# A change to a kernel

A Trainium2 kernel in raw Bass. Each change is traced through the code before it is run; then its result is given, and at the end why.

## The inputs

From the reference program:

~~~python
kernel_name = 'mk_perceiver_d1_seqx_r8_52bae2'
~~~

The reference program's inputs, by name, type and shape:

~~~text
x: float32 [64, 32, 256]
ctx_2048: float32 [64, 257, 256]
L0_xattn_wq: float32 [256, 256]
L0_xattn_bq: float32 [256]
L0_xattn_wkv: float32 [512, 256]
L0_xattn_bkv: float32 [512]
L0_xattn_wp: float32 [256, 256]
L0_xattn_bp: float32 [256]
L0_attn_Wq: float32 [256, 2048]
L0_attn_bq: float32 [2048]
L0_attn_Wk: float32 [256, 512]
L0_attn_bk: float32 [512]
L0_attn_Wv: float32 [256, 512]
L0_attn_bv: float32 [512]
L0_attn_Wo: float32 [2048, 256]
L0_attn_bo: float32 [256]
L0_ffn_gate_w: float32 [32, 256]
L0_ffn_Wg: float32 [32, 256, 96]
L0_ffn_Wu: float32 [32, 256, 96]
L0_ffn_Wd: float32 [32, 96, 256]
L0_ffn_cWg: float32 [16, 256, 128]
L0_ffn_cWu: float32 [16, 256, 128]
L0_ffn_cWd: float32 [16, 128, 256]
~~~

## The kernel

This version passes the check below. Parts that the changes do not touch are left out, as marked.

~~~python
import concourse.bass as bass
from concourse import mybir
from contextlib import ExitStack
F32 = mybir.dt.float32
F32R = mybir.dt.float32r
ALU = mybir.AluOpType
ACT = mybir.ActivationFunctionType
AX = mybir.AxisListType.X
P = 128
D = 256
DC = D // P
NB, NQ, NK = 64, 32, 257
T = NB * NQ
NT = T // P
BT = P // NQ
XH, XD = 16, 16
RB = XH // 4
RW = D // RB
KP = NK + 1
SH, SD, KV = 16, 128, 4
SG = SH // KV
GT = 4
GW = GT * P
NG = NT // GT
NE, EI = 32, 96
# ... lines 26 to 37 left out
def f32(ap):
    return ap.bitcast(F32)
class Steps:
    def __init__(self, eng, sem):
        self.eng, self.sem, self.base, self.n = eng, sem, 0, 0
    def begin(self, i, per_round, before=0):
# ... lines 44 to 50 left out
def program(nc, t, out):
    vlast_dram = nc.dram_tensor("vlast_scratch", (NB, D), F32, kind="Internal").ap()
    ctx = ExitStack()
    with ctx:
        X = ctx.enter_context(nc.sbuf_tensor("resid", [P, NT, D], F32))
        otok = ctx.enter_context(nc.sbuf_tensor("otok", [P, NT, D], F32))
        wpT_h = ctx.enter_context(nc.sbuf_tensor("wpT_h", [P, DC, D], F32R))
        wpT_l = ctx.enter_context(nc.sbuf_tensor("wpT_l", [P, DC, D], F32R))
# ... lines 59 to 62 left out
        ps = ctx.enter_context(nc.psum_tensor("ps", [P, 8, 512], F32))
# ... lines 64 to 80 left out
        last = nc.vector.bn_stats(stats[:, j, :], X[:, g * GT + j, :])
    steps.then(last)
    for j in range(GT):
        last = nc.vector.bn_aggr(mv[:, g * GT + j, :], stats[:, j, :])
# ... lines 85 to 88 left out
        last = nc.vector.tensor_scalar(xn[:, j, :], X[:, n, :], mv[:, n, 0:1], rstd[:, n:n + 1], ALU.subtract, ALU.mult)
# ... lines 90 to 101 left out
class CrossFirst:
    def __init__(self, nc, t, ctx):
        sb = lambda n, s, d=F32: ctx.enter_context(nc.sbuf_tensor(n, s, d))
        sem = lambda n: ctx.enter_context(nc.semaphore(n))
# ... lines 106 to 111 left out
        self.bv_b = sb("bv_bc", [P, D])
# ... lines 113 to 116 left out
        self.ctx_loaded = [sem(f"ctx_loaded{b}") for b in range(BT)]
        self.b_loaded = sem("bias_loaded")
        self.mask_step, self.ones_ready = sem("mask_step"), sem("ones_ready")
    def load(self, sp):
        sp.dma_start(self.wraw[:, :, :], self.t["wkvT"].rearrange("(c p) o -> p c o", p=P)).then_inc(self.w_loaded, 16)
        sp.dma_start(self.bk[:, :], self.t["xbk"]).then_inc(self.b_loaded, 16)
        sp.dma_start(self.bv_b[:, :], self.t["xbv"].partition_broadcast(P)).then_inc(self.b_loaded, 16)
# ... lines 124 to 126 left out
    def prepare(self, pool):
# ... lines 128 to 131 left out
        nc.gpsimd.affine_select(out=mask, in_=mask, compare_op=ALU.is_ge, fill=0.0, base=0,
                                pattern=[[-XD, 8], [0, NQ]], channel_multiplier=1).then_inc(self.mask_step, 1)
        pool.wait_ge(self.mask_step, 2)
        nc.gpsimd.affine_select(out=mask, in_=mask, compare_op=ALU.is_ge, fill=0.0, base=XD - 1,
                                pattern=[[XD, 8], [0, NQ]], channel_multiplier=-1).then_inc(self.mask_step, 1)
# ... lines 137 to 141 left out
        nc.gpsimd.tensor_tensor(self.wkv_l[:, :, :], self.wraw[:, :, :], f32(hi), ALU.subtract).then_inc(self.w_split, 1)
class SelfWeights:
    COLS = (SH + 2 * KV) * SD
    CHUNK = COLS // 4
    def __init__(self, nc, t, ctx):
        self.nc, self.t = nc, t
        self.parts = [ctx.enter_context(nc.sbuf_tensor(f"sWqkv_{x}", [P, DC, self.COLS], F32R)) for x in ("hi", "lo")]
# ... lines 149 to 152 left out
    def load(self, sp, raw):
        for n in range(4):
            if n >= 2:
                sp.wait_ge(self.split_done, n - 1)
            cols = slice(n * self.CHUNK, (n + 1) * self.CHUNK)
            sp.dma_start(raw[:, n % 2], self.t["sWqkv"][:, cols].rearrange("(c p) n -> p c n", p=P)).then_inc(self.loaded[n % 2], 16)
    def split(self, pool, raw, ones):
        for n in range(4):
            hi, lo = (w[:, :, n * self.CHUNK:(n + 1) * self.CHUNK] for w in self.parts)
# ... lines 162 to 165 left out
            self.nc.gpsimd.tensor_tensor(lo, raw[:, n % 2], f32(hi), ALU.subtract).then_inc(self.split_done, 1)
def phase_queries(nc, t, X, wpT_h, wpT_l, ident, mv, rstd, ps, qT, vlast_dram, first, self_w):
    ctx = ExitStack()
    with ctx:
        sb = lambda n, s, d=F32: ctx.enter_context(nc.sbuf_tensor(n, s, d))
        sem = lambda n: ctx.enter_context(nc.semaphore(n))
# ... lines 172 to 183 left out
        bv_b = sb("bv_b", [P, D])
# ... lines 185 to 213 left out
        def _(sp):
            sp.dma_start(wraw[:, 0], t["xwq"].rearrange("(c p) i -> p c i", p=P)).then_inc(w_loaded[0], 16)
            for g in range(NG):
                sp.dma_start(X[:, g * GT:(g + 1) * GT, :],
                             t["x"][g * GW:(g + 1) * GW, :].rearrange("(n p) d -> p n d", p=P)).then_inc(x_loaded[g], 16)
# ... lines 219 to 236 left out
        def _(act):
            nc.scalar.preload_act_table(ACT.Sqrt)
            act.dma_start(bq_b[:, :], t["xbq"].partition_broadcast(P)).then_inc(b_loaded, 16)
            act.dma_start(bv_b[:, :], t["xbv"].partition_broadcast(P)).then_inc(b_loaded, 16)
            act.dma_start(clast[:, :, :], t["clast"].rearrange("(c p) b -> p c b", p=P)).then_inc(v_loaded, 16)
            act.dma_start(wv32[:, :, :], t["wvT"].rearrange("(c p) o -> p c o", p=P)).then_inc(v_loaded, 16)
            def weight_hi(w):
                act.wait_ge(w_turned, w + 1)
                act.activation((wqT_h, wpT_h)[w][:, :, :], ps[:, 6, :].rearrange("p (c o) -> p c o", c=DC), ACT.Copy).then_inc(w_hi, 1)
# ... lines 246 to 249 left out
            def queries_hi(g):
                act.wait_ge(q_turned, g + 1)
                act.activation(qT[0][:, :, g * GW:(g + 1) * GW], ps[:, 4:6, :], ACT.Copy, scale=float(XD) ** -0.5).then_inc(q_copied, 1)
# ... lines 253 to 280 left out
        def _(dve):
            steps = Steps(dve, dve_step)
            def weight(w):
                amax, scale, rscale = wamax[:, w, :], wscale[:, w, :], wrs[:, w, :]
                rows = lambda a: a.unsqueeze(2).broadcast_to([P, DC, D])
# ... lines 286 to 292 left out
                nc.vector.tensor_tensor(wdeq[:, w], wints[:, w], rows(scale), ALU.mult).then_inc(w_deq, 1)
            def weight_lo(w):
                dve.wait_ge(w_hi, w + 1)
                lo, hi = ((wqT_l, wqT_h), (wpT_l, wpT_h))[w]
                nc.vector.tensor_tensor(lo[:, :, :], ps[:, 6, :].rearrange("p (c o) -> p c o", c=DC), f32(hi[:, :, :]),
                                        ALU.subtract).then_inc(w_split, 1)
            def last_values():
                dve.wait_ge(vlast_mm, 1)
                nc.vector.tensor_tensor(vlast[:, :], ps[0:NB, 7, 0:D], bv_b[0:NB, :], ALU.add).then_inc(vlast_ready, 1)
            def statistics(g):
# ... lines 303 to 305 left out
                nc.vector.tensor_scalar(rstd[:, tiles], mv[:, tiles, 1], EPS, None, ALU.add).then_inc(var_ready, 1)
# ... lines 307 to 326 left out
            for g in range(NG):
# ... lines 328 to 339 left out
                cols = slice(g * GW, (g + 1) * GW)
                nc.vector.scalar_tensor_tensor(out=qT[1][:, :, cols], in0=ps[:, 4:6, :], scalar=float(XD) ** -0.5,
                                               in1=f32(qT[0][:, :, cols]), op0=ALU.mult, op1=ALU.subtract).then_inc(q_split, 1)
# ... lines 343 to 382 left out
THREE = ((0, 0), (0, 1), (1, 0))
def phase_cross(nc, t, X, otok, so, ps, qT, ident, vlast_dram, first):
    ctx = ExitStack()
    with ctx:
        sb = lambda n, s, d=F32: ctx.enter_context(nc.sbuf_tensor(n, s, d))
        sem = lambda n: ctx.enter_context(nc.semaphore(n))
        wkv_h, wkv_l, craw, mask, ctx_loaded = first.wkv_h, first.wkv_l, first.craw, first.mask, first.ctx_loaded
        bk, bv_b = first.bk, first.bv_b
# ... lines 391 to 401 left out
        amax, scale, rs = sb("amax_o", [P, 1]), sb("scale_o", [P, 1]), sb("rs_o", [P, 1])
        rounded = sb("rounded_o", [P, D])
        probs = sb("probs", [P, RB, KP])
# ... lines 405 to 409 left out
        vl_loaded = [sem(f"vl_loaded{b}") for b in range(BT)]
# ... lines 411 to 415 left out
        p_turned, pT_dve, pT_act = sem("p_turned"), sem("pT_dve"), sem("pT_act")
        rinv_ready, o_mm, o_ready, last_ready = sem("rinv_ready"), sem("o_mm"), sem("o_ready"), sem("last_ready")
# ... lines 418 to 427 left out
        def _(sp):
            for b in range(BT):
                sp.dma_start(vl[:, b, :], vlast_dram[b].partition_broadcast(P)).then_inc(vl_loaded[b], 16)
            with sp.Fori(0, NT - 1) as it:
                for b in range(BT):
                    sp.wait_ge(ctx_split, it * BT + b + 1)
                    sp.dma_start(craw[:, b], t["ctxT"][bass.ds(it * BT + BT + b, 1)].rearrange("a (c p) k -> p (a c) k", p=P)) \
                        .then_inc(ctx_loaded[b], 16)
                    sp.wait_ge(last_ready, it * BT + b + 1)
# ... lines 437 to 439 left out
        def _(pool):
# ... lines 441 to 443 left out
            def prepare(n, slot):
                u = slot % 2
                pool.wait_ge(ctx_hi, n + 1)
                nc.gpsimd.tensor_tensor(cl[:, u, :, 0:NK], craw[:, slot], f32(ch[:, u, :, 0:NK]), ALU.subtract).then_inc(ctx_split, 1)
# ... lines 448 to 452 left out
            def last_key(n, it, b):
# ... lines 454 to 456 left out
                nc.gpsimd.tensor_tensor(last_part[:, b % 2], vl[:, b, :].rearrange("p (r d) -> p r d", r=RB),
                                        probs[:, :, NK - 1:NK].broadcast_to([P, RB, RW]), ALU.mult).then_inc(last_ready, 1)
            def one(it, b, more):
                last_key(it * BT + b, it, b)
                if b == 0:
                    x = X[:, bass.ds(it, 1), :].rearrange("p n d -> p (n d)")
                    nc.gpsimd.tensor_tensor(x, x, first.bp_b[:, :], ALU.add).then_inc(bp_added, 1)
                if more == 2:
                    pool.wait_ge(s_mm, (it * BT + b + 1) * RB)
                    prepare(it * BT + b + 2, (b + 2) % BT)
# ... lines 467 to 471 left out
        def _(act):
            act.wait_ge(first.b_loaded, 48)
            def context_hi(n, slot, loads):
                act.wait_ge(ctx_loaded[slot], loads * 16)
                act.activation(ch[:, slot % 2, :, 0:NK], craw[:, slot], ACT.Copy).then_inc(ctx_hi, 1)
# ... lines 477 to 480 left out
            def exps(n, u):
                for r in range(RB):
                    act.wait_ge(nmax_ready, n * 2 + r // 2 + 1)
                    act.activation(probs[:, r, 0:NK], ps[:, r, 0:NK], ACT.Exp, bias=nmax[:, u, r:r + 1],
                                   accum_out=rsum[:, u, r:r + 1]).then_inc(exp_done, 1)
            def one(it, b, more):
                n = it * BT + b
                if more >= 2:
                    act.wait_ge(v_mm, n + 1)
                    context_hi(n + 2, (b + 2) % BT, it + 1 + (b + 2) // BT)
                if more >= 1:
                    keys_hi(n + 1, (b + 1) % 2)
                act.wait_ge(p_turned, n * 2 + 2)
                act.activation(pT[:, 1, :], ps[:, 5, :], ACT.Copy).then_inc(pT_act, 1)
# ... lines 495 to 503 left out
        def _(dve):
            dve.wait_ge(first.b_loaded, 48)
            def keys_lo(n, u):
                for c in range(DC):
                    dve.wait_ge(k_hi, n * DC + c + 1)
                    nc.vector.scalar_tensor_tensor(out=kl[:, u, c, :], in0=ps[:, 4 + c, 0:KP], scalar=bk[:, c:c + 1],
                                                   in1=f32(kh[:, u, c, :]), op0=ALU.add, op1=ALU.subtract).then_inc(k_split, 1)
            def values(n, u):
                dve.wait_ge(v_mm, n + 1)
                nc.vector.tensor_tensor(v[:, u], ps[:, 6, :].rearrange("p (k d) -> p k d", k=2),
                                        bv_b[:, :].unsqueeze(1).broadcast_to([P, 2, D]), ALU.add).then_inc(v_ready, 1)
# ... lines 515 to 519 left out
            def quantise(tile, step):
                if step:
                    dve.wait_ge(quant_step, tile * 5 + step)
                else:
                    dve.wait_ge(o_stored, tile * BT + BT)
# ... lines 525 to 528 left out
                elif step == 2:
                    ins = nc.vector.tensor_scalar(scale[:, :], amax[:, :], 1.0 / QMAX, 1e-8, ALU.mult, ALU.max)
                elif step == 3:
                    ins = nc.vector.reciprocal(rs[:, :], scale[:, :])
                else:
                    ins = nc.vector.tensor_scalar(rounded[:, :], otile[:, :], rs[:, :], ROUND, ALU.mult, ALU.add)
# ... lines 535 to 538 left out
            def one(it, b, more, before):
                n, u = it * BT + b, b % 2
# ... lines 541 to 550 left out
                dve.wait_ge(p_turned, n * 2 + 1)
# ... lines 552 to 559 left out
                dve.wait_ge(o_mm, n + 1)
                dve.wait_ge(last_ready, n + 1)
                nc.vector.tensor_tensor(osum[:, :], ps[:, 7, 0:D], last_part[:, u].rearrange("p r d -> p (r d)"), ALU.add).then_inc(o_ready, 1)
                dve.wait_ge(rinv_ready, n + 1)
                dve.wait_ge(o_ready, n + 1 + O_CREDIT)
                for h in range(4):
                    rows = slice(h * NQ, (h + 1) * NQ)
                    dst = otile[b * NQ:(b + 1) * NQ, :].rearrange("p (r h d) -> p r h d", r=RB, h=4)[:, :, h, :]
                    src = osum[rows, :].rearrange("p (r h d) -> p r h d", r=RB, h=4)[:, :, h, :]
                    last = nc.vector.tensor_tensor(dst, src, rinv[rows, u, :].unsqueeze(2).broadcast_to([NQ, RB, XD]), ALU.mult)
# ... lines 570 to 573 left out
            for b in range(BT):
                one(0, b, 2, None)
            with dve.Fori(0, NT - 2) as before:
                for b in range(BT):
                    one(before + 1, b, 2, before)
            for b in range(BT):
                one(NT - 1, b, min(2, BT - 1 - b), NT - 2)
# ... lines 581 to 583 left out
        def _(pe):
# ... lines 585 to 587 left out
            def keys(n, u):
                pe.wait_ge(ctx_split, n + 1)
                for o in range(DC):
                    for m, (c, (i, j)) in enumerate((c, x) for c in range(DC) for x in THREE):
# ... lines 592 to 594 left out
            def values(n, u):
                for kb in range(2):
                    for m, (c, (i, j)) in enumerate((c, x) for c in range(DC) for x in THREE):
# ... lines 598 to 600 left out
            def scores(n, u):
                pe.wait_ge(k_split, (n + 1) * DC)
                pe.wait_ge(q_masked, n + 1)
                for r in range(RB):
                    rows = slice(r % 2 * 4, r % 2 * 4 + 4)
                    for m, (i, j) in enumerate(THREE):
                        last = nc.tensor.matmul(ps[:, r, 0:KP], q2[i][:, u, r // 2, rows, :].rearrange("p h n -> p (h n)"),
                                                k2[j][:, u, r // 2, :], start=m == 0, stop=m == 2)
                    last.then_inc(s_mm, 1)
            def one(it, b, more):
                n, u = it * BT + b, b % 2
# ... lines 612 to 616 left out
                for kb in range(2):
                    if more >= 1:
                        pe.wait_ge(k_split, (n + 1) * DC + kb + 1)
                    for r in range(RB):
                        last = nc.tensor.transpose(ps[:, 4 + kb, r * P:(r + 1) * P], probs[:, r, kb * P:(kb + 1) * P], ident[:, :])
                    last.then_inc(p_turned, 1)
                if more >= 1:
                    scores(n + 1, 1 - u)
# ... lines 625 to 629 left out
                for r in range(RB):
                    cols = slice(r * RW, (r + 1) * RW)
                    for kb in range(2):
                        last = nc.tensor.matmul(ps[:, 7, cols], pT[:, kb, r * P:(r + 1) * P], v[:, u, kb, cols],
                                                start=kb == 0, stop=kb == 1)
                last.then_inc(o_mm, 1)
            keys(0, 0)
            values(0, 0)
            scores(0, 0)
            rounds(pe, one)
def phase_project(nc, t, X, otok, so, wpT_h, wpT_l, ident, mv, rstd, ps, xT, W, x_h, x_l):
    HH = SH // 2
    ctx = ExitStack()
    with ctx:
        sb = lambda n, s, d=F32: ctx.enter_context(nc.sbuf_tensor(n, s, d))
        sem = lambda n: ctx.enter_context(nc.semaphore(n))
# ... lines 646 to 650 left out
        intsT = sb("intsT_p", [P, DC, GW], F32R)
# ... lines 652 to 659 left out
        x_hi, x_split = sem("x_hi"), sem("x_split")
# ... lines 661 to 665 left out
        def _(sp):
            for n in range(2):
                sp.dma_start(wraw[:, n], t["sWo"][n * HH * SD:(n + 1) * HH * SD, :].rearrange("(h p) o -> p h o", p=P)).then_inc(w_loaded[n], 16)
            sp.dma_start(bo_b[:, :], t["sbo"].partition_broadcast(P)).then_inc(b_loaded, 16)
        @block.gpsimd
        def _(pool):
            nc.gpsimd.memset(shift[:, :], -ROUND).then_inc(shift_ready, 1)
            pool.wait_ge(b_loaded, 16)
            for n in range(2):
                hi, lo = (half(w, n) for w in W["o"])
                pool.wait_ge(w_hi, n + 1)
                nc.gpsimd.tensor_tensor(lo, wraw[:, n], f32(hi), ALU.subtract).then_inc(w_split, 1)
            for g in range(NG):
                x = X[:, g * GT:(g + 1) * GT, :]
                pool.wait_ge(xn_ready, g + 1)
                nc.gpsimd.tensor_tensor(x, x, bo_b[:, :].unsqueeze(1).broadcast_to([P, GT, D]), ALU.add).then_inc(bias_added, 1)
                if g == 1:
                    pool.wait_ge(x_hi, 1)
                    nc.gpsimd.tensor_tensor(x_l[:, :, :], xT[:, :, 0:GW], f32(x_h[:, :, :]), ALU.subtract).then_inc(x_split, 1)
        @block.scalar
        def _(act):
# ... lines 687 to 689 left out
            def weights_hi(n):
                act.wait_ge(w_loaded[n], 16)
                act.activation(half(W["o"][0], n), wraw[:, n], ACT.Copy).then_inc(w_hi, 1)
# ... lines 693 to 696 left out
            for g in range(NG):
                tiles = slice(g * GT, (g + 1) * GT)
# ... lines 699 to 706 left out
                act.activation(xT[:, :, g * GW:(g + 1) * GW], ps[:, bank:bank + 2, :], ACT.Copy).then_inc(xn_copied, 1)
                if g == 1:
                    act.activation(x_h[:, :, :], xT[:, :, 0:GW], ACT.Copy).then_inc(x_hi, 1)
        @block.vector
        def _(dve):
            steps = Steps(dve, dve_step)
            for g in range(NG):
                tiles = slice(g * GT, (g + 1) * GT)
                dve.wait_ge(y_mm, g + 1)
                for j in range(GT):
                    n = g * GT + j
                    last = nc.vector.scalar_tensor_tensor(out=X[:, n, :], in0=ps[:, 2 + j // 2, j % 2 * D:(j % 2 + 1) * D],
                                                          scalar=so[:, n:n + 1], in1=X[:, n, :], op0=ALU.mult, op1=ALU.add)
# ... lines 720 to 722 left out
                nc.vector.tensor_scalar(rstd[:, tiles], mv[:, tiles, 1], EPS, None, ALU.add).then_inc(var_ready, 1)
# ... lines 724 to 748 left out
                    turn_ints(g + 2)
def phase_self(nc, t, X, otok, so, wpT_h, wpT_l, ident, mv, rstd, ps, self_w):
    with ExitStack() as outer:
        sb = lambda n, s, d=F32: outer.enter_context(nc.sbuf_tensor(n, s, d))
        W = dict(self_w.W, o=[sb(f"sWo_{x}", [P, SH, D], F32R) for x in ("hi", "lo")])
        xT = sb("xT_self", [P, DC, T])
        x_h, x_l = sb("x_h", [P, DC, GW], F32R), sb("x_l", [P, DC, GW], F32R)
        phase_project(nc, t, X, otok, so, wpT_h, wpT_l, ident, mv, rstd, ps, xT, W, x_h, x_l)
        phase_attend(nc, t, X, ident, mv, ps, xT, W, x_h, x_l)
def phase_attend(nc, t, X, ident, mv, ps, xT, W, x_h, x_l):
    GB = GW // NQ
    NPROJ = GT + KV * (SG + 1)
    O_BANK = (4, 2, 3, 5)
    ctx = ExitStack()
    with ctx:
        sb = lambda n, s, d=F32: ctx.enter_context(nc.sbuf_tensor(n, s, d))
        sem = lambda n: ctx.enter_context(nc.semaphore(n))
# ... lines 766 to 787 stand in the diff
        Y_CREDIT = 2
        def proj_index(kv, j):
            return kv * (SG + 1) + j + (GT if kv else 0)
        def value_index(j):
            return SG + 1 + j
        ON_ACT = [proj_index(kv, j) for kv in range(KV) for j in range(0, SG + 1, 2)]
        def copies(n):
            on_act = sum(m < n for m in ON_ACT)
            return on_act, n - on_act
        def by_batch(a):
            return a.rearrange("p (b n) -> p b n", b=GB)
        def groups(eng, one):
            one(0, None, True, False)
            with eng.Fori(0, NG - 2) as i:
                one(i + 1, i, False, False)
            one(NG - 1, NG - 2, False, True)
        def following(g, kv):
            return (g, kv + 1) if kv + 1 < KV else (g + 1, 0)
        @block.sync
        def _(sp):
            sp.dma_start(bq[:, :], t["sbq"]).then_inc(b_loaded, 16)
            sp.dma_start(bk[:, :], t["sbk"]).then_inc(b_loaded, 16)
            sp.dma_start(bv_b[:, :], t["sbv"].partition_broadcast(P)).then_inc(b_loaded, 16)
        @block.gpsimd
# ... lines 812 to 825 stand in the diff
            def project_copy(g, kv, j):
                if j % 2 == 0:
                    n = proj_index(kv, j)
# ... lines 829 to 854 stand in the diff
            def project_copy(g, kv, j):
                if j % 2:
                    n = proj_index(kv, j)
                    dve.wait_ge(proj_mm, g * NPROJ + n + 1)
# ... lines 859 to 867 stand in the diff
                    x = X[:, bass.ds(g * GT + 2 * half, 2), :].rearrange("p n d -> p (n d)")
                    nc.vector.tensor_tensor(x, x, ps[:, 6 + half, :], ALU.add).then_inc(y_added, 1)
            def one(g, before, first, last_group):
                for kv in range(KV):
                    n = g * KV + kv + 1
                    more = not (last_group and kv == KV - 1)
                    scores = ps[:, 4, :].rearrange("p (b k) -> p b k", b=GB)
# ... lines 875 to 881 stand in the diff
                            project_copy(*following(g, kv), j)
                    dve.wait_ge(s_exp, n)
                    nc.vector.tensor_reduce(psum_[:, :], probs[:, :, :], AX, ALU.add).then_inc(s_sum, 1)
                    dve.wait_ge(s_sum, n)
                    nc.vector.reciprocal(pinv[:, :], psum_[:, :]).then_inc(s_inv, 1)
                    dve.wait_ge(s_inv, n)
                    nc.vector.tensor_tensor(probs[:, :, :], probs[:, :, :], pinv[:, :].unsqueeze(2).broadcast_to([P, GB, NQ]),
                                            ALU.mult).then_inc(probs_ready, 1)
# ... lines 890 to 901 stand in the diff
                        add_output(before, KV - 1)
                    if last_group and kv:
                        dve.wait_ge(y_added, (NG - 1) * KV * 2 + Y_CREDIT)
                        group_stats(nc, steps, X, stats, mv, kv - 1)
                    for j in range(GT):
                        dve.wait_ge(o_hi, (g * KV + kv) * GT + j + 1)
                        dst = o_l[:, :, j * P:(j + 1) * P].rearrange("p h (b n) -> p b h n", b=BT)
                        hi = f32(o_h[:, :, j * P:(j + 1) * P]).rearrange("p h (b n) -> p b h n", b=BT)
                        nc.vector.tensor_tensor(dst, ps[:, O_BANK[j], :].rearrange("p (b h n) -> p b h n", b=BT, h=SG), hi,
                                                ALU.subtract).then_inc(o_split, 1)
                    if kv == KV - 1 and not last_group:
# ... lines 913 to 919 stand in the diff
            groups(dve, one)
            add_output(NG - 1, KV - 1)
        @block.tensor
        def _(pe):
            x2, o2 = (x_h, x_l), (o_h, o_l)
            def copied(g, n):
                on_act, on_dve = copies(n + 1)
                if n in ON_ACT:
                    pe.wait_ge(proj_act, g * copies(NPROJ)[0] + on_act)
                else:
                    pe.wait_ge(proj_dve, g * copies(NPROJ)[1] + on_dve)
            def bank_free(g, n):
                if n >= 2:
                    copied(g, n - 2)
            def project(g, kv):
                if kv == 0 and not (isinstance(g, int) and g == 0):
                    pe.wait_ge(x_split, g)
                for j in range(SG + 1):
                    n = proj_index(kv, j)
                    bank_free(g, n)
                    w, col = (W["q"], (kv * SG + j) * SD) if j < SG else (W["k"], kv * SD)
                    for m, (c, (a, b)) in enumerate((c, x) for c in range(DC) for x in THREE):
                        last = nc.tensor.matmul(ps[:, n % 2, :], w[a][:, c, col:col + SD], x2[b][:, c, :],
                                                start=m == 0, stop=m == 3 * DC - 1)
                    last.then_inc(proj_mm, 1)
            def values(g):
                for j in range(GT):
                    n = value_index(j)
                    bank_free(g, n)
                    for m, (c, (a, b)) in enumerate((c, x) for c in range(DC) for x in THREE):
                        last = nc.tensor.matmul(ps[:, n % 2, :], x2[a][:, c, j * P:(j + 1) * P], W["v"][b][:, c, :],
                                                start=m == 0, stop=m == 3 * DC - 1)
                    last.then_inc(proj_mm, 1)
            def score(g, kv):
                copied(g, proj_index(kv, SG - 1))
                copied(g, proj_index(kv, SG))
                for b in range(GB):
                    cols = slice(b * NQ, min(b * NQ + P, GW))
                    last = nc.tensor.matmul(ps[:, 4, cols], q[:, b].rearrange("p h n -> p (h n)"), k[:, cols], start=True, stop=True)
                last.then_inc(s_mm, 1)
            def project_output(g, kv):
                for j in range(GT):
                    if j % 2 == 0:
                        pe.wait_ge(y_added, (g * KV + kv) * 2 + j // 2 + 1)
                    for m, (h, (a, b)) in enumerate((h, x) for h in range(SG) for x in THREE):
# ... lines 965 to 967 left out
                        last.then_inc(y_mm, 1)
            def one(g, before, first, last_group):
                for kv in range(KV):
                    n = g * KV + kv
                    more = not (last_group and kv == KV - 1)
                    start = first and kv == 0
                    if more:
                        project(*following(g, kv))
                    if not start:
                        pe.wait_ge(o_split, n * GT)
                    if not more:
                        project_output(g, kv - 1)
                    pe.wait_ge(probs_ready, n + 1)
                    for j in range(GT):
                        last = nc.tensor.transpose(ps[:, 5, j * P:(j + 1) * P],
                                                   probs[:, j * BT:(j + 1) * BT, :].rearrange("p b k -> p (b k)"), ident[:, :])
                    last.then_inc(p_turned, 1)
                    if kv and more:
# ... lines 986 to 996 stand in the diff
                        pe.wait_ge(o_split, n * GT + 1)
                        score(*following(g, kv))
            project(0, 0)
            values(0)
            score(0, 0)
            groups(pe, one)
            pe.wait_ge(o_split, NG * KV * GT)
            project_output(NG - 1, KV - 1)
class ExpertWeights:
    SHAPES = {"g": [P, DC, BW], "u": [P, DC, BW], "d": [P, SB, D]}
    def __init__(self, nc, t, ctx):
        sb = lambda n, s, d=F32: ctx.enter_context(nc.sbuf_tensor(n, s, d))
        self.nc, self.t = nc, t
        self.raw = {n: sb(f"raw_{n}", s) for n, s in self.SHAPES.items()}
        self.hi = {n: sb(f"hi_{n}", [s[0], 2, *s[1:]], F32R) for n, s in self.SHAPES.items()}
        self.lo = {n: sb(f"lo_{n}", [s[0], 2, *s[1:]], F32R) for n, s in self.SHAPES.items()}
        self.ones = sb("ones", [P, 1])
        self.loaded, self.hi_done, self.split_done, self.ones_ready = (ctx.enter_context(nc.semaphore(n)) for n in (
# ... lines 1015 to 1020 left out
    def split(self, pool, k, slot):
        pool.wait_ge(self.loaded, (k + 1) * 16 * len(self.SHAPES))
        for n in self.SHAPES:
            r = self.raw[n][:, :, :]
            one = self.ones[:, :].unsqueeze(2).broadcast_to(list(r.shape))
            self.nc.gpsimd.tensor_tensor(self.hi[n][:, slot], r, one, ALU.mult).then_inc(self.hi_done, 1)
        pool.wait_ge(self.hi_done, (k + 1) * len(self.SHAPES))
        for n in self.lo:
            last = self.nc.gpsimd.tensor_tensor(self.lo[n][:, slot], self.raw[n][:, :, :], f32(self.hi[n][:, slot]), ALU.subtract)
# ... lines 1030 to 1032 left out
        sb = lambda n, s, d=F32: outer.enter_context(nc.sbuf_tensor(n, s, d))
# ... lines 1034 to 1038 left out
def phase_route(nc, t, X, ident, mv, rstd, ps, x_h, x_l, cw, weights):
    TOP = 4
    ctx = ExitStack()
    with ctx:
        sb = lambda n, s, d=F32: ctx.enter_context(nc.sbuf_tensor(n, s, d))
        sem = lambda n: ctx.enter_context(nc.semaphore(n))
# ... lines 1045 to 1048 left out
        x32 = sb("x32", [P, 2, DC, GW])
# ... lines 1050 to 1058 left out
        shifted, expd, soft, weight = (sb(n, [P, NT, NE]) for n in ("shift_r", "expd", "soft", "weight"))
# ... lines 1060 to 1064 left out
        xn_ready, xn_turned, x_hi, x_split = sem("xn_ready"), sem("xn_turned"), sem("x_hi"), sem("x_split")
# ... lines 1066 to 1082 left out
        def _(act):
            for n, tiles in enumerate((slice(0, NT - GT), slice(NT - GT, NT))):
                act.wait_ge(var_ready, n + 1)
                act.activation(std[:, tiles], rstd[:, tiles], ACT.Sqrt).then_inc(std_ready, 1)
            for g in range(NG):
                bank = g % 2 * 2
                act.wait_ge(xn_turned, g + 1)
                act.activation(x_h[:, :, g * GW:(g + 1) * GW], ps[:, bank:bank + 2, :], ACT.Copy).then_inc(x_hi, 1)
                if g >= 2:
                    act.wait_ge(l_mm, g - 1)
                act.activation(x32[:, g % 2], ps[:, bank:bank + 2, :], ACT.Copy).then_inc(x_copied, 1)
            act.wait_ge(shift_ready, 1)
            act.activation(expd[:, :, :], shifted[:, :, :], ACT.Exp).then_inc(exp_ready, 1)
            act.wait_ge(weight_ready, 1)
            for g in range(NG):
                tiles = slice(g * GT, (g + 1) * GT)
                act.activation(by_unit[:, tiles].rearrange("p n e u -> p (n e) u"),
                               weight[:, tiles, :].rearrange("p n e -> p (n e)").unsqueeze(2).broadcast_to([P, GT * NE, EP]),
                               ACT.Copy).then_inc(by_unit_ready, 1)
            for g in range(NG):
                act.wait_ge(cw_turned, g + 1)
                act.activation(cw[:, 0, g * GW:(g + 1) * GW], ps[:, g, :], ACT.Copy).then_inc(cw_act, 1)
        @block.vector
        def _(dve):
            steps = Steps(dve, dve_step)
            def split(g):
                dve.wait_ge(x_copied, g + 1)
                cols, bank = slice(g * GW, (g + 1) * GW), g % 2 * 2
                nc.vector.tensor_tensor(x_l[:, :, cols], ps[:, bank:bank + 2, :], f32(x_h[:, :, cols]), ALU.subtract).then_inc(x_split, 1)
# ... lines 1112 to 1115 left out
            early, late = slice(0, NT - GT), slice(NT - GT, NT)
            nc.vector.tensor_scalar(rstd[:, early], mv[:, early, 1], EPS, None, ALU.add).then_inc(var_ready, 1)
            group_stats(nc, steps, X, stats, mv, NG - 1)
            nc.vector.tensor_scalar(rstd[:, late], mv[:, late, 1], EPS, None, ALU.add).then_inc(var_ready, 1)
            for n, tiles in enumerate((early, late)):
# ... lines 1121 to 1132 left out
            over = lambda a: a.unsqueeze(2).broadcast_to([P, NT, NE])
            steps.then(v.tensor_reduce(norm[:, :], all_(logits), AX, ALU.max))
            v.tensor_tensor(all_(shifted), all_(logits), over(norm[:, :]), ALU.subtract).then_inc(shift_ready, 1)
# ... lines 1136 to 1144 left out
            steps.then(v.tensor_reduce(count[:, :], all_(above), AX, ALU.add))
            steps.then(v.tensor_scalar(left[:, :], count[:, :], -1.0, float(TOP), ALU.mult, ALU.add))
            src, s = equal, 1
            while s < NE:
                dst = scan[0] if src is not scan[0] else scan[1]
                steps.then(v.tensor_tensor(row(dst), row(src), row(src, s), ALU.add))
# ... lines 1151 to 1153 left out
            steps.then(v.tensor_tensor(all_(chosen), all_(first), all_(above), ALU.add))
            dve.wait_ge(exp_ready, 1)
            steps.then(v.tensor_reduce(norm[:, :], all_(expd), AX, ALU.add))
# ... lines 1157 to 1159 left out
            steps.then(v.tensor_reduce(norm[:, :], all_(soft), AX, ALU.add))
# ... lines 1161 to 1164 left out
            steps.then(v.tensor_reduce(all_(small), pairs, AX, ALU.add))
            for g in range(NG):
                tiles = slice(g * GT, (g + 1) * GT)
                v.tensor_scalar(small_by_unit[:, tiles].rearrange("p n c u -> p (n c) u"),
                                small[:, tiles, :].rearrange("p n c -> p (n c)").unsqueeze(2).broadcast_to([P, GT * NC, CP]),
                                SMALL_SCALE, None, ALU.mult).then_inc(small_ready, 1)
            for g in range(NG):
                dve.wait_ge(cw_turned, NG + g + 1)
                v.tensor_copy(cw[:, 1, g * GW:(g + 1) * GW], ps[:, 4 + g, :]).then_inc(cw_dve, 1)
# ... lines 1174 to 1199 left out
def phase_mix(nc, X, ps, x_h, x_l, cw, weights, out):
    ctx = ExitStack()
    with ctx:
        sb = lambda n, s, d=F32: ctx.enter_context(nc.sbuf_tensor(n, s, d))
        sem = lambda n: ctx.enter_context(nc.semaphore(n))
        hi, lo = weights.hi, weights.lo
        silu = sb("silu", [P, 2, GW])
        gated = sb("gated", [P, 2, GW])
        a = sb("act_raw", [P, 2, SB, GW])
        a_h, a_l = sb("act_h", [P, 2, SB, GW], F32R), sb("act_l", [P, 2, SB, GW], F32R)
# ... lines 1210 to 1219 left out
        def _(sp):
# ... lines 1221 to 1223 left out
            for g in range(NG):
                sp.wait_ge(y_added, ((NBLK - 1) * UNITS + g + 1) * 2 + Y_ADDED_CREDIT)
                sp.dma_start(out[g * GW:(g + 1) * GW, :].rearrange("(n p) d -> p n d", p=P), X[:, g * GT:(g + 1) * GT, :]).then_inc(stored, 16)
            sp.wait_ge(stored, 16 * NG)
        @block.gpsimd
        def _(pool):
# ... lines 1230 to 1233 left out
            def split_activations(k, ks):
                with pool.Fori(0, UNITS // 2) as gg:
                    for gu in range(2):
                        for s in range(SB):
                            pool.wait_ge(a_hi, (k * UNITS + gg * 2 + gu) * SB + s + 1)
                            nc.gpsimd.tensor_tensor(a_l[:, gu, s, :], a[:, gu, s, :], f32(a_h[:, gu, s, :]), ALU.subtract).then_inc(a_split, 1)
# ... lines 1240 to 1251 left out
        def _(act):
            with act.Fori(0, NBLK * UNITS // 2) as pair:
                for gu in range(2):
                    unit = pair * 2 + gu
                    for s in range(SB):
# ... lines 1257 to 1260 left out
                        act.activation(a_h[:, gu, s, :], a[:, gu, s, :], ACT.Copy).then_inc(a_hi, 1)
        @block.vector
        def _(dve):
            def unit_of(kind, k, gg, gu):
                g = gg * 2 + gu
                unit = k * UNITS + g
                for s in range(SB):
# ... lines 1268 to 1273 left out
                    nc.vector.tensor_tensor(a[:, gu, s, :], gated[:, s % 2, :], cw[:, kind, bass.ds(g * GW, GW)], ALU.mult).then_inc(a_ready, 1)
            def add_output(k, gg, gu):
                unit = k * UNITS + gg * 2 + gu
                for half in range(2):
                    dve.wait_ge(y_mm, unit * 2 + half + 1 + Y_MM_CREDIT)
                    x = X[:, bass.ds((gg * 2 + gu) * GT + 2 * half, 2), :].rearrange("p n d -> p (n d)")
                    nc.vector.tensor_tensor(x, x, ps[:, 6 + half, :], ALU.add).then_inc(y_added, 1)
# ... lines 1281 to 1288 left out
        def _(pe):
            x2 = (x_h, x_l)
            w2 = {n: (hi[n], lo[n]) for n in lo}
            with pe.Fori(0, NBLK // 2) as kk:
                for ks in range(2):
                    k = kk * 2 + ks
                    with pe.Fori(0, UNITS // 2) as gg:
                        pe.wait_ge(weights.split_done, k + 1)
                        for gu in range(2):
                            cols = bass.ds((gg * 2 + gu) * GW, GW)
                            for s in range(SB):
                                n = (k * UNITS + gg * 2 + gu) * SB + s + 1
                                units = slice(s * P, (s + 1) * P)
# ... lines 1302 to 1349 left out
~~~

## The check

Each version is built for the chip and then run in the instruction-level simulator with its race detector on. The run must end, and the outputs must be finite and agree with the reference within bounds. A version can fail by a data race, a semaphore race, a deadlock, NaN or inf, wrong values, a read of memory that it has not written, or a refusal by the build. The simulator fills memory that was never written with NaN and refuses most reads of bytes that still belong to an earlier tile. The race detector takes semaphore waits and drains, with what follows from them, as order. Queue order serves between TensorE's matmuls and transposes, except in the row-tile case below; on another engine it does not order a compute instruction's write after an earlier compute instruction's read, whatever the distance. It also counts as data races, when nothing orders them, two engines on one PSUM bank and 32-partition quadrant, reads included; two matmuls from different row tiles of one tiling mode into one bank and quadrant; and two Pool instructions in which different Q7 cores both read or both write the same 16 partitions, the cores being counted from each operand's start partition. A wait on an engine's compute instruction covers its earlier compute instructions. Most reads of SBUF or PSUM bytes last written under another tensor's name are refused, padding included.

## Change 1, to the kernel above

~~~diff
--- before.py
+++ after.py
@@ -766,22 +766,23 @@
         q = sb("q_self", [P, GB, SG, NQ])
         k = sb("k_self", [P, GW])
         o_h, o_l = sb("o_h", [P, SG, GW], F32R), sb("o_l", [P, SG, GW], F32R)
-        v = sb("v_self", [P, GT, KV * SD])
+        v = sb("v_self", [P, 2, KV * SD])
+        v_h, v_l = sb("v_h", [P, GT, KV * SD], F32R), sb("v_l", [P, GT, KV * SD], F32R)
         bq, bk = sb("sbq", [P, SH]), sb("sbk", [P, KV])
         bv_b = sb("sbv_b", [P, KV * SD])
         ones = sb("ones_self", [P, 1])
         smax = sb("smax", [P, GB])
         stats = sb("stats_s", [P, GT, 6])
-        shifted = sb("shifted", [P, GB, NQ])
         probs = sb("probs_self", [P, GB, NQ])
         psum_, pinv = sb("prob_sum", [P, GB]), sb("prob_inv", [P, GB])
-        pdiag = sb("pdiag", [P, GT, BT, P])
+        pdiag_h, pdiag_l = sb("pdiag_h", [P, GT, BT, P], F32R), sb("pdiag_l", [P, GT, BT, P], F32R)
         b_loaded, ones_ready = sem("b_loaded"), sem("ones_ready")
         x_hi, x_split = sem("x_hi"), sem("x_split")
         proj_mm, proj_act, proj_dve = sem("proj_mm"), sem("proj_act"), sem("proj_dve")
         s_mm, s_max, s_shifted, s_exp, s_sum, s_inv, probs_ready = (sem(n) for n in (
             "s_mm", "s_max", "s_shifted", "s_exp", "s_sum", "s_inv", "probs_ready"))
-        p_turned, pdiag_zero, pdiag_act, pdiag_dve = sem("p_turned"), sem("pdiag_zero"), sem("pdiag_act"), sem("pdiag_dve")
+        p_turned, pdiag_zero, pdiag_hi, pdiag_lo = sem("p_turned"), sem("pdiag_zero"), sem("pdiag_hi"), sem("pdiag_lo")
+        v_hi, v_split = sem("v_hi"), sem("v_split")
         o_mm, o_hi, o_split = sem("o_mm"), sem("o_hi"), sem("o_split")
         y_mm, y_added, dve_step = sem("y_mm"), sem("y_added"), sem("dve_step")
         block = ctx.enter_context(nc.Block())
@@ -812,14 +813,15 @@
         def _(pool):
             pool.sem_inc(y_added, Y_CREDIT)
             nc.gpsimd.memset(ones[:, :], 1.0).then_inc(ones_ready, 1)
-            nc.gpsimd.memset(pdiag[:, :, :, :], 0.0).then_inc(pdiag_zero, 1)
+            for a in (pdiag_h, pdiag_l):
+                nc.gpsimd.memset(f32(a[:, :, :, :]), 0.0).then_inc(pdiag_zero, 1)
             pool.wait_ge(ones_ready, 1)
-            for g in range(1, NG):
-                cols = slice(g * GW, (g + 1) * GW)
-                pool.wait_ge(proj_mm, g * NPROJ)
+            for g in range(NG - 1):
+                cols = slice((g + 1) * GW, (g + 2) * GW)
+                pool.wait_ge(proj_mm, (g + 1) * NPROJ)
                 nc.gpsimd.tensor_tensor(x_h[:, :, :], xT[:, :, cols], ones[:, :].unsqueeze(2).broadcast_to([P, DC, GW]),
                                         ALU.mult).then_inc(x_hi, 1)
-                pool.wait_ge(x_hi, g)
+                pool.wait_ge(x_hi, g + 1)
                 nc.gpsimd.tensor_tensor(x_l[:, :, :], xT[:, :, cols], f32(x_h[:, :, :]), ALU.subtract).then_inc(x_split, 1)
         @block.scalar
         def _(act):
@@ -829,26 +831,33 @@
                     act.wait_ge(proj_mm, g * NPROJ + n + 1)
                     dst, bias = (q[:, :, j, :], bq[:, kv * SG + j:kv * SG + j + 1]) if j < SG else (by_batch(k[:, :]), bk[:, kv:kv + 1])
                     act.activation(dst, by_batch(ps[:, n % 2, :]), ACT.Identity, bias=bias).then_inc(proj_act, 1)
+            def values_hi(g):
+                for j in range(GT):
+                    act.wait_ge(proj_dve, g * copies(NPROJ)[1] + copies(value_index(j) + 1)[1])
+                    act.activation(v_h[:, j, :], v[:, j % 2, :], ACT.Copy).then_inc(v_hi, 1)
             def one(g, before, first, last_group):
                 for kv in range(KV):
                     act.wait_ge(s_shifted, g * KV + kv + 1)
-                    act.activation(probs[:, :, :], shifted[:, :, :], ACT.Exp, scale=float(SD) ** -0.5).then_inc(s_exp, 1)
+                    act.activation(probs[:, :, :], probs[:, :, :], ACT.Exp, scale=float(SD) ** -0.5).then_inc(s_exp, 1)
                     if not (last_group and kv == KV - 1):
                         for j in range(SG + 1):
                             project_copy(*following(g, kv), j)
                     act.wait_ge(p_turned, g * KV + kv + 1)
-                    for b in range(2):
+                    for b in range(BT):
                         rows = slice(b * NQ, (b + 1) * NQ)
-                        last = act.activation(pdiag[rows, :, b, :], ps[rows, 5, :].rearrange("p (j n) -> p j n", j=GT), ACT.Copy)
-                    last.then_inc(pdiag_act, 1)
+                        act.activation(pdiag_h[rows, :, b, :], ps[rows, 5, :].rearrange("p (j n) -> p j n", j=GT), ACT.Copy) \
+                            .then_inc(pdiag_hi, 1)
                     for j in range(GT):
                         act.wait_ge(o_mm, (g * KV + kv) * GT + j + 1)
                         dst = o_h[:, :, j * P:(j + 1) * P].rearrange("p h (b n) -> p b h n", b=BT)
                         act.activation(dst, ps[:, O_BANK[j], :].rearrange("p (b h n) -> p b h n", b=BT, h=SG), ACT.Copy).then_inc(o_hi, 1)
+                    if kv == KV - 1 and not last_group:
+                        values_hi(g + 1)
             act.wait_ge(b_loaded, 48)
-            act.wait_ge(pdiag_zero, 1)
+            act.wait_ge(pdiag_zero, 2)
             for j in range(SG + 1):
                 project_copy(0, 0, j)
+            values_hi(0)
             groups(act, one)
         @block.vector
         def _(dve):
@@ -859,9 +868,17 @@
                     nc.vector.tensor_scalar(q[:, :, j, :], by_batch(ps[:, n % 2, :]), bq[:, kv * SG + j:kv * SG + j + 1], None,
                                             ALU.add).then_inc(proj_dve, 1)
             def values_copy(g):
+                def lo(j):
+                    dve.wait_ge(v_hi, g * GT + j + 1)
+                    nc.vector.tensor_tensor(v_l[:, j, :], v[:, j % 2, :], f32(v_h[:, j, :]), ALU.subtract).then_inc(v_split, 1)
                 for j in range(GT):
                     dve.wait_ge(proj_mm, g * NPROJ + value_index(j) + 1)
-                    nc.vector.tensor_tensor(v[:, j, :], ps[:, value_index(j) % 2, :], bv_b[:, :], ALU.add).then_inc(proj_dve, 1)
+                    if j >= 2:
+                        dve.wait_ge(v_split, g * GT + j - 1)
+                    nc.vector.tensor_tensor(v[:, j % 2, :], ps[:, value_index(j) % 2, :], bv_b[:, :], ALU.add).then_inc(proj_dve, 1)
+                    if j:
+                        lo(j - 1)
+                lo(GT - 1)
             def add_output(g, kv):
                 for half in range(2):
                     dve.wait_ge(y_mm, (g * KV + kv) * 2 + half + 1)
@@ -875,7 +892,7 @@
                     dve.wait_ge(s_mm, n)
                     nc.vector.tensor_reduce(smax[:, :], scores, AX, ALU.max).then_inc(s_max, 1)
                     dve.wait_ge(s_max, n)
-                    nc.vector.tensor_tensor(shifted[:, :, :], scores, smax[:, :].unsqueeze(2).broadcast_to([P, GB, NQ]),
+                    nc.vector.tensor_tensor(probs[:, :, :], scores, smax[:, :].unsqueeze(2).broadcast_to([P, GB, NQ]),
                                             ALU.subtract).then_inc(s_shifted, 1)
                     if more:
                         for j in range(2):
@@ -890,12 +907,12 @@
                     if more:
                         for j in range(2, SG + 1):
                             project_copy(*following(g, kv), j)
-                    dve.wait_ge(p_turned, n)
-                    dve.wait_ge(pdiag_act, n)
-                    for b in range(2, BT):
+                    for b in range(BT):
+                        dve.wait_ge(pdiag_hi, (n - 1) * BT + b + 1)
                         rows = slice(b * NQ, (b + 1) * NQ)
-                        last = nc.vector.tensor_copy(pdiag[rows, :, b, :], ps[rows, 5, :].rearrange("p (j n) -> p j n", j=GT))
-                    last.then_inc(pdiag_dve, 1)
+                        last = nc.vector.tensor_tensor(pdiag_l[rows, :, b, :], ps[rows, 5, :].rearrange("p (j n) -> p j n", j=GT),
+                                                       f32(pdiag_h[rows, :, b, :]), ALU.subtract)
+                    last.then_inc(pdiag_lo, 1)
                     if kv:
                         add_output(g, kv - 1)
                     elif not first:
@@ -913,7 +930,7 @@
                         values_copy(g + 1)
             steps = Steps(dve, dve_step)
             dve.wait_ge(b_loaded, 48)
-            dve.wait_ge(pdiag_zero, 1)
+            dve.wait_ge(pdiag_zero, 2)
             for j in range(SG + 1):
                 project_copy(0, 0, j)
             values_copy(0)
@@ -986,11 +1003,14 @@
                         project_output(g, kv - 1)
                     elif kv == 0 and not first:
                         project_output(before, KV - 1)
-                    pe.wait_ge(pdiag_act, n + 1)
-                    pe.wait_ge(pdiag_dve, n + 1)
+                    if kv == 0:
+                        pe.wait_ge(v_split, (g + 1) * GT)
+                    pe.wait_ge(pdiag_lo, n + 1)
                     for j in range(GT):
-                        nc.tensor.matmul(ps[:, O_BANK[j], :], v[:, j, kv * SD:(kv + 1) * SD], pdiag[:, j].rearrange("p b n -> p (b n)"),
-                                         start=True, stop=True).then_inc(o_mm, 1)
+                        for m, (x, y) in enumerate(THREE):
+                            last = nc.tensor.matmul(ps[:, O_BANK[j], :], (v_h, v_l)[x][:, j, kv * SD:(kv + 1) * SD],
+                                                    (pdiag_h, pdiag_l)[y][:, j].rearrange("p b n -> p (b n)"), start=m == 0, stop=m == 2)
+                        last.then_inc(o_mm, 1)
                     if more:
                         if kv == KV - 1:
                             values(g + 1)
~~~

### Trace

1. The hunks, in order.
- H1: `v` shrinks to `[P, 2, 512]`; new F32R `v_h`, `v_l` `[P, 4, 512]`; `shifted` is removed; `pdiag` becomes F32R `pdiag_h`, `pdiag_l`; new semaphores `pdiag_hi`, `pdiag_lo`, `v_hi`, `v_split`.
- H2 (Pool): two memsets through `f32(...)`, each `pdiag_zero` +1; the `x_h`/`x_l` loop is reindexed.
- H3 (ScalarE): new `values_hi`; Exp runs in place on `probs`; four copies from bank 5 into `pdiag_h`, each `pdiag_hi` +1; waits for `pdiag_zero` 2.
- H4 (VectorE): `values_copy` alternates `v[:, j % 2]` and writes `v_l`.
- H5 (VectorE): the max subtraction writes `probs`.
- H6 (VectorE): `pdiag_l` = bank 5 minus `pdiag_h`, per quadrant.
- H7: VectorE waits for `pdiag_zero` 2.
- H8 (TensorE): waits `v_split`, `pdiag_lo`; three matmuls per `O_BANK[j]`.

2. Constants. GT=4, KV=4, SG=4, NG=4, BT=4, GW=512, GB=16, NPROJ=4+4·5=24. `proj_index(0, j)`=0..4, `value_index`=5..8, `proj_index(1, j)`=9..13. ON_ACT={0,2,4,9,11,13,14,16,18,19,21,23}, so `copies(24)`=(12,12). VectorE takes 1,3,5,6,7,8,10,12,15,17,20,22.

3. Space. Per partition: `v` 8→4 KiB, `v_h`+`v_l` +16, `shifted` −2, pdiag 8→16. Net +18 KiB. Visible live tensors in KiB: X 16, otok 16, wpT 4, sWqkv 2×24=48, sWo 2×16=32, xT 16, x_h/x_l 8, q 8, k 2, o_h/o_l 16, v 4, v_h/v_l 16, bv_b 2, probs 2, pdiag 16: 206. The removal of `shifted` and halving of `v` are already in that figure. Small ones in bytes: bq 64, bk 16, ones 4, smax 64, stats 96, psum_ 64, pinv 64 = 372. Sum 210,944+372 = 211,316 bytes. The Trainium skill, SBUF — State Buffer, gives about 208 KiB usable, leaving about 1,500 bytes. `ident`, `mv`, `rstd`, `so` are allocated in left-out lines; from their uses, 512+128+64+64 = 768, giving 212,084, about 750 bytes under. Whether the `CrossFirst` tensors or anything else are still live stands in left-out lines. The printed lines fit, narrowly.

4. H2 loop. New g=0..2 gives the waits `proj_mm` 24, 48, 72 and `x_hi` 1, 2, 3, and columns 512 onward: identical to the old g=1..3.

5. H2 memsets against later writers. Both engines wait `pdiag_zero` ≥ 2, after both memsets; TensorE follows through `pdiag_lo`. Off-diagonal zeros are written under the names `pdiag_h`, `pdiag_l`. Both memsets start at partition 0, so each core keeps its partitions. Is an fp32-view write legal for a tensor read by an F32R matmul? Every other F32R operand in the printed code is written through its F32R view. The Trainium skill does not say whether the build demands this; it stays an open risk.

6. `probs` in place, writer VectorE, trip n (1-based). `tensor_tensor(probs, scores, ...)` waits `s_mm` ≥ n. Last earlier readers of `probs`: the transposes of trip n−1. TensorE issues `score(*following(g, kv))`, which increments `s_mm`, after those transposes, and a wait on a TensorE instruction covers earlier ones. The normalising multiply of trip n−1 precedes the transposes through `probs_ready`. Exp waits `s_shifted` n; the reduce waits `s_exp` n. Chain closed; trip 1 has no earlier reader.

7. `values_hi` counts. j=0: `copies(6)[1]` = 6−3 = 3, the third VectorE increment, which is value 5. j=1..3 give 4, 5, 6. In group g+1 the base is 12(g+1); VectorE runs project copies j=1, 3 of (g+1, 0) in trip kv=3, then `values_copy(g + 1)`: counts +3..+6. They match. `proj_dve` has one incrementing engine.

8. `v` slot reuse within a group. j=2 writes slot 0 after `v_split` ≥ 4g+1, which is `lo(0)`, itself after `v_hi` ≥ 4g+1. j=3 waits 4g+2, `lo(1)`. Both readers covered.

9. `v` slot reuse across groups. j=0 of group g+1 overwrites slot 0, read by `lo(2)` of group g on the same engine, with no wait of its own. Indirect order: it waits `proj_mm` ≥ 24(g+1)+6, from `values(g + 1)`, issued on TensorE after `pe.wait_ge(v_split, (g + 1) * GT)` at kv=0 of group g. That count is `lo(3)` of group g, which covers `lo(2)` and, through `v_hi`, ScalarE's reads. Closed for slots 0 and 1.

10. `v_h`, `v_l` overwrite. `values_hi(g + 1)` comes after `act.wait_ge(o_mm, (g*4+3)*4 + 4)`, the last o matmul of group g, which covers the earlier ones reading `v_h`. VectorE's reads of old `v_h` are covered through `v_split` then `o_mm`. `lo` waits `v_hi`, which carries the same order to `v_l`. `lo(j)` reads `v[:, j % 2]` after `v_hi`, which follows `proj_dve`. TensorE reads after `v_split` ≥ 4, 8, 12, 16; total increments 16.

11. Bank 5. ScalarE reads quadrant b after `p_turned`; VectorE reads quadrant b only after `pdiag_hi` ≥ 4(n−1)+b+1, while ScalarE is on quadrant b+1. The Trainium skill, PSUM — Partial Sum Buffer, allows different quadrants of one bank together. The removed `dve.wait_ge(p_turned, n)` is carried through `pdiag_hi`. `O_BANK[3]`=5: its matmuls wait `pdiag_lo` ≥ n+1, the last VectorE read, covering all eight reads, so dropping the `pdiag_act` wait loses nothing. Next transposes wait `o_split` ≥ n·GT, unchanged.

12. `pdiag_h`, `pdiag_l` overwrite. ScalarE's copy waits `p_turned` of this trip, whose transposes come after the previous o matmuls; those followed `pdiag_lo`, covering VectorE's old reads. VectorE's write follows through `pdiag_hi`.

13. Operands. H6 has one PSUM input and one SBUF input, both starting at partition 32b; out F32R in SBUF. H8: stationary `[128,128]` F32R, moving `[128,512]` F32R, one bank, `start` on m=0 only; the three terms of THREE sum hi·hi, hi·lo, lo·hi. `o_mm` still counts 4 per trip.

14. Deadlock, prologue. TensorE `values(0)`: n=5 needs copy 3 (VectorE), n=6 copy 4 (ScalarE, before `values_hi(0)`), n=7 `proj_dve` 3, n=8 `proj_dve` 4. VectorE: v0, v1, `lo(0)` needs `v_hi` 1, needing `proj_dve` 3, already given. v2, `lo(1)`, v3, `lo(2)`, `lo(3)` proceed alike.

15. Deadlock, kv=3 of g=0. ScalarE copies `o_h` after `o_mm` 13..16, then `values_hi(1)` waits `proj_dve` 15. VectorE finishes `o_l`, then v0 needs `proj_mm` 30; TensorE gives it after `copied(1, 3)`, done earlier. ScalarE's next Exp needs the shift that VectorE issues after `values_copy`, which still needs only `values_hi` from ScalarE. `project(1, 1)` n=9 needs `proj_dve` 17, given inside `values_copy`. The last group skips both. No cycle.

16. Weighing. No race, miscount or cycle appears. The riskiest new access is the cross-group write of `v[:, j % 2, :]`, closed by `pe.wait_ge(v_split, (g + 1) * GT)`. Two build risks remain open: space within about 1 KiB of the limit with left-out allocations, and the fp32-view memset on F32R matmul operands. Neither is shown as a fault by the printed lines. The forecast is a pass, with a build refusal the main alternative.

Verdict before the run: it passes the check (chance of passing: 57 in 100).

### Result

The version passed the check.

## Why change 1 passed

A near version failed with a data race:

~~~text
RaceCondition: Single-core race (core 0)
WRITE(v_self) without proper synchronization with prior op READ(v_self) which is DVE instruction #1050, but this WRITE is only synchronized with DVE instructions through #1048.
Prior Instruction I-2706 : DVE TensorTensor wait:S[v_hi]>=1 out=[dt.float32r@v_l_set:[[2048, 128], [1, 512]]] in=[dt.float32@v_self_set:[[1024, 128], [1, 512]], dt.float32@v_h_set:[[2048, 128], [1, 512]]] op=AluOpType.subtract  update:S[v_split]++1
[cut]
~~~

From that version to this one:

~~~diff
--- before.py
+++ after.py
@@ -874,4 +874,6 @@
                 for j in range(GT):
                     dve.wait_ge(proj_mm, g * NPROJ + value_index(j) + 1)
+                    if j >= 2:
+                        dve.wait_ge(v_split, g * GT + j - 1)
                     nc.vector.tensor_tensor(v[:, j % 2, :], ps[:, value_index(j) % 2, :], bv_b[:, :], ALU.add).then_inc(proj_dve, 1)
                     if j:
~~~

The change halves `v` to `[P, 2, KV * SD]`, so within one `values_copy` each slot is written twice. The write `v[:, j % 2, :]` at j=2 reuses slot 0, which ScalarE's `values_hi` copy and VectorE's `lo(0)` have read. The line that keeps this right is `if j >= 2: dve.wait_ge(v_split, g * GT + j - 1)`. For g=0, j=2 waits for `v_split` 1, the completion of `lo(0)`, and j=3 waits for 2, from `lo(1)`. Each `lo` waited on `v_hi`, so ScalarE's read is covered too.

The near version lacks only these two lines. Its message names the prior read: a DVE subtract with `wait:S[v_hi]>=1`, reading `v_self` and `v_h`, writing `v_l`. That is `lo(0)` of group 0. The printed text does not show the writing instruction; it is likely the j=2 bias add, whose one remaining wait, on `proj_mm`, does not follow from `lo(0)`.

The deciding rule is the check's own: outside TensorE, queue order does not order a compute instruction's write after an earlier compute instruction's read. The message names a VectorE read, and in the printed lines only VectorE writes `v`, so the rule falls on two VectorE instructions. Across groups, slots 0 and 1 are covered by `pe.wait_ge(v_split, (g + 1) * GT)` ahead of `values(g + 1)`. Behaviour on a chip: not run.

The trace in hindsight. Step 8 decided it: its waits 4g+1 and 4g+2 are the lines the near version lacks. Step 9 closed the cross-group reuse, which step 16 ranked riskiest, whereas the near run failed on the reuse inside a group. Step 3 rested on left-out allocations and on sizes inferred for `ident`, `mv`, `rstd` and `so`; its sums recount correctly (211,316 and 212,084 bytes). The result settles both open doubts for the build and simulator: the tensors fit, and the memsets through `f32(...)` on the F32R `pdiag_h` and `pdiag_l` were accepted. Neither settles anything about the chip.

To carry over. When a change shrinks a buffer to alternating slots such as `v[:, j % 2]`, list every earlier reader of each slot, those on the writer's own VectorE queue included. Find a semaphore wait that covers them before the rewrite, both inside the loop and across its repeats.
